# A change to a kernel

A Trainium2 kernel in raw Bass. Each change is traced through the code before it is run; then its result is given, and at the end why.

## The inputs

The reference program's inputs, by name, type and shape:

~~~text
L0_attn_x: float32 [32, 512, 256]
L0_attn_Wq: float32 [256, 256]
L0_attn_bq: float32 [256]
L0_attn_Wk: float32 [256, 256]
L0_attn_bk: float32 [256]
L0_attn_Wv: float32 [256, 256]
L0_attn_bv: float32 [256]
L0_attn_Wo: float32 [256, 256]
L0_attn_bo: float32 [256]
L0_ffn_ln_gamma: float32 [256]
L0_ffn_ln_beta: float32 [256]
L0_ffn_fc1_q: int32 [256, 1024]
L0_ffn_fc1_scales: float32 [2, 1024]
L0_ffn_fc1_bias: float32 [1024]
L0_ffn_fc2_q: int32 [1024, 256]
L0_ffn_fc2_scales: float32 [8, 256]
L0_ffn_fc2_bias: float32 [256]
~~~

## The kernel

This version passes the check below. Parts that the changes do not touch are left out, as marked.

~~~python
from contextlib import ExitStack
import concourse.bass as bass
from concourse import mybir
import numpy as np
F32 = mybir.dt.float32
F32R = mybir.dt.float32r
I32 = mybir.dt.int32
ALU = mybir.AluOpType
ACT = mybir.ActivationFunctionType
P = 128
EPS = 1e-5
class Event:
    def __init__(self, sem, per, step=1, early=0):
        self.sem, self.per, self.step, self.early = sem, per, step, early
    def done(self, instruction):
        return instruction.then_inc(self.sem, self.step)
    def value(self, batch, k):
        return (batch + self.early) * (self.per * self.step) + (k + 1) * self.step
class Waiter:
    def __init__(self, engine, i):
        self.engine, self.i, self.known = engine, i, {}
# ... lines 22 to 24 left out
    def need(self, event, shift=0, k=None):
        k = event.per - 1 if k is None else k
        if self.known.get((id(event), shift), -1) >= k:
            return
        self.known[(id(event), shift)] = k
        value = event.value(self.i + shift, k)
        if not isinstance(value, int) or value > 0:
            self.engine.wait_ge(event.sem, value)
def build(nc, x, wq_t, bq, wk_t, bk, wv_t, bv, wo_t, bo, gamma, beta, q1, sc1, b1, q2, sc2, b2, out):
    B, S, D = x.shape
    F = q1.shape[1]
    HEADS = 16
    HD = D // HEADS
    C = S // P
    T = D // P
    HT = HEADS // T
# ... lines 41 to 46 stand in the diff
    assert D == 2 * P and S == 4 * P and HD == 16 and G1 == T and G2 == FT
    x_v = x.rearrange("b (c p) d -> b p c d", p=P)
    out_v = out.rearrange("b (c p) d -> b p c d", p=P)
    with ExitStack() as ctx:
        def sb(name, shape, dtype=F32):
            return ctx.enter_context(nc.sbuf_tensor(name, shape, dtype))
        def bank(name):
            return ctx.enter_context(nc.psum_tensor(name, [P, 512], F32))
        def sem(name):
            return ctx.enter_context(nc.semaphore(name))
        w_hi = {n: sb(f"w{n}_hi", [P, T, D], F32R) for n in "qkvo"}
        w_lo = {n: sb(f"w{n}_lo", [P, T, D], F32R) for n in "qkvo"}
        w1_q = sb("w1_q", [P, T, F], F32R)
        w2_hi, w2_lo = sb("w2_hi", [P, FT, D], F32R), sb("w2_lo", [P, FT, D], F32R)
# ... lines 61 to 67 stand in the diff
        minus_half = sb("minus_half", [P, C])
        bias_qk = sb("bias_qk", [P, 2, T])
        bias_qkm = sb("bias_qkm", [P, 2, T])
        bias_qk1 = sb("bias_qk1", [P, 2, T])
        scale_1 = sb("scale_1", [P, T, FT])
        bias_1 = sb("bias_1", [P, FT])
        beta_w1 = sb("beta_w1", [P, T, FT])
        bias_1in = sb("bias_1in", [P, FT])
        gamma_c, beta_c, bv_c = sb("gamma_c", [P, T]), sb("beta_c", [P, T]), sb("bv_c", [P, T])
        bias_o = sb("bias_o", [P, D])
        bias_2 = sb("bias_2", [P, D])
        x_in = sb("x_in", [P, C, D])
        xb = sb("xb", [P, C, D])
        x_hat = sb("x_hat", [P, C, D])
        xt_hi, xt_lo = sb("xt_hi", [P, T, S], F32R), sb("xt_lo", [P, T, S], F32R)
# ... lines 83 to 100 stand in the diff
        ve1, rstd1 = sb("ve1", [P, C]), sb("rstd1", [P, C])
        tiny = sb("tiny", [P, 6, C])
        stage_qkvo = {n: t for n, t in zip("qkvo", (phi_q, phi_k, k_tok, x1))}
        half_w2 = [P, FT // 2, D]
# ... lines 105 to 107 left out
        w1_i = [staged(probs[t][:, :, :]) for t in range(T)]
        w2_i = [v_pad[:, 2 * n:2 * n + 2, :, :, :].rearrange("p c r a x -> p (c r a x)").rearrange("p (g n) -> p g n", n=D)
                for n in range(2)]
        sc2_b = [staged(silu_f[:, 2 * n:2 * n + 2, :], half_w2) for n in range(2)]
        w2_f = [hn2, res]
        num = [bank(f"num{t}") for t in range(T)]
        state_acc = bank("state_acc")
        sc = [bank(f"sc{r}") for r in range(2)]
        ring = [bank(f"ring{n}") for n in range(3)]
        USES = ["v1", "ht0", "ht1", "f1a", "f1b", "f2a", "f2b", "f3a", "rb0", "f3b", "rb1", "f4a", "f4b",
                "f5a", "f5b", "f6a", "f6b", "f7a", "f7b", "xt0", "xt1", "k0", "q0", "z0", "z1", "wo0", "wo1"]
        NEXT_USES = {"xt0", "xt1", "k0", "q0"}
# ... lines 120 to 126 stand in the diff
            return state_acc[:, n:n + HT]
        def ring_bank(use):
            return BORROWED[use] if use in BORROWED else ring[USES.index(use) % 3]
        def ev(name, per, **more):
            return Event(sem(name), per, **more)
        load = ev("load", 1, step=16)
        ln1_st = ev("ln1_st", 1)
        ln1_mv = ev("ln1_mv", 1)
        ln1_ve = ev("ln1_ve", 1)
        ln1_r = ev("ln1_r", 1)
        xhat = ev("xhat", 1)
        e_xb = ev("e_xb", 1)
        xt_pe, xt_h, xt_l = ev("xt_pe", T), ev("xt_h", T), ev("xt_l", T)
        qk_pe, qk_exp, qk_clip, phi = ev("qk_pe", 2 * T), ev("qk_exp", 2 * T), ev("qk_clip", 2 * T), ev("phi", 2 * T)
        v_pe, v_sb = ev("v_pe", C // 2), ev("v_sb", C)
# ... lines 142 to 147 stand in the diff
        masked = [ev(f"masked{r}", len(VE_MASKS[r])) for r in range(2)]
        copied, po_masked = ev("copied", len(POOL_MASKS)), ev("po_masked", len(POOL_MASKS))
        def need_masked(w, u, r):
            if u in VE_MASKS[r]:
                w.need(masked[r], 0, VE_MASKS[r].index(u))
            else:
                w.need(po_masked, 0, POOL_MASKS.index(u))
        upd_pe, snap = ev("upd_pe", C - 1), ev("snap", C - 1)
        av_pe = ev("av_pe", U)
        den_pe, rden, rspread, rb_pe, rb_sb = ev("den_pe", 1), ev("rden", 1), ev("rspread", 1), ev("rb_pe", T), ev("rb_sb", T)
        attn, at_h, at_l = ev("attn", T), ev("at_h", T), ev("at_l", T)
        wo_pe, e_x1 = ev("wo_pe", C // 2), ev("e_x1", C // 2)
        ln2_v = ev("ln2_v", 7)
        ln2_p = ev("ln2_p", 2)
        e_hn2 = ev("e_hn2", C)
        F_ = dict(early=1)
        e_hn, res_a, e_res = ev("e_hn", 1, **F_), ev("res_a", 1, **F_), ev("e_res", 1, **F_)
        ht_pe, ht_h, ht_l = ev("ht_pe", T, **F_), ev("ht_h", T, **F_), ev("ht_l", T, **F_)
        f_pe = ev("f_pe", T * FT, **F_)
        f_a, f_b = ev("f_a", FT, **F_), ev("f_b", FT, **F_)
        silu, sh, sl = ev("silu", FT, **F_), ev("sh", FT, **F_), ev("sl", FT, **F_)
        z_pe, e_out = ev("z_pe", C // 2, **F_), ev("e_out", C // 2, **F_)
        store = ev("store", 2, step=16, **F_)
        Waiter.idle = sem("idle")
        p_const, p_bias, p_dma = sem("p_const"), sem("p_bias"), sem("p_dma")
        p_wdma = {n: sem(f"p_wdma_{n}") for n in ("k", "q", "v", "o", "1", "2")}
        p_split_a, p_split_v, p_v, p_pe = sem("p_split_a"), sem("p_split_v"), sem("p_v"), sem("p_pe")
        LAST_READ = {
            "v1": (v_sb, 3), "ht0": (ht_l, 0), "ht1": (ht_l, 1), "rb0": (rb_sb, 0),
            "rb1": (rb_sb, 1), "z0": (e_out, 0), "z1": (e_out, 1), "wo0": (e_x1, 0), "wo1": (e_x1, 1),
            "xt0": (xt_l, 0), "xt1": (xt_l, 1), "k0": (phi, 0), "q0": (phi, 1),
        } | {f"f{j}{ab}": ((f_a, f_b)["ab".index(ab)], j) for j in range(FT) for ab in "ab"}
        def batch_shift(use):
            return -1 if use in FFN_USES else 1 if use in NEXT_USES else 0
        def free_bank(w, use, present):
            if use == "v0":
# ... lines 184 to 193 stand in the diff
            while True:
                earlier = m < 0
                other = USES[m % len(USES)]
                shift = batch_shift(other) - earlier
                exists = other in present or (earlier and not (isinstance(w.i, int) and w.i + shift >= B))
                if USES.index(other) % 3 == USES.index(use) % 3 and exists:
# ... lines 200 to 203 left out
        def pe_split3(e, target, pairs):
            n = 0
            for (lh, ll), (rh, rl) in pairs:
                for a, b in ((lh, rh), (lh, rl), (ll, rh)):
                    last = e.matmul(target, a, b, start=(n == 0), stop=(n == 3 * len(pairs) - 1))
                    n += 1
# ... lines 210 to 216 stand in the diff
            last = pe_split3(e, qk_bank("kq".index(n), m)[:, :], [
                ((w_hi[n][:, t, cols], w_lo[n][:, t, cols]), (xt_hi[:, t, :], xt_lo[:, t, :])) for t in range(T)])
            qk_pe.done(last)
        def pe_tokens(e, w, n, lhs, use, present, event):
            free_bank(w, use, present)
            for h in range(2):
                toks = slice((2 * int(use[-1]) + h) * P, (2 * int(use[-1]) + h + 1) * P)
                last = pe_split3(e, ring_bank(use)[:, h * D:(h + 1) * D], [
                    ((lhs[0][:, t, toks], lhs[1][:, t, toks]), (w_hi[n][:, t, :], w_lo[n][:, t, :])) for t in range(T)])
            event.done(last)
        def pe_transposes(e, w, src, t, use, present, event, chunk_ready=None):
            free_bank(w, use, present)
            for c in range(C):
                if chunk_ready:
                    chunk_ready(c)
                last = e.transpose(ring_bank(use)[:, c * P:(c + 1) * P], src[:, c, t * P:(t + 1) * P], ident[:, :])
            event.done(last)
        def pe_iteration(e, i, A, Fn, N):
            w = Waiter(e, i)
            present = {u for u in USES if (Fn if u in FFN_USES else N if u in NEXT_USES else A)}
# ... lines 237 to 243 left out
            def fc1(j):
# ... lines 245 to 248 left out
                for t in range(T):
                    use = f"f{j}{'ab'[t]}"
                    free_bank(w, use, present)
                    e.matmul(ring_bank(use)[:, :], w1_q[:, t, cols], gt_hi[:, t, :], start=True, stop=False)
                    f_pe.done(e.matmul(ring_bank(use)[:, :], w1_q[:, t, cols], gt_lo[:, t, :], start=False, stop=True))
            def fc2(c):
                if not Fn:
                    return
                w.need(sh, -1)
                w.need(sl, -1)
                n, h = divmod(c, 2)
                if h == 0:
                    free_bank(w, f"z{n}", present)
                toks = slice(c * P, (c + 1) * P)
                last = pe_split3(e, ring_bank(f"z{n}")[:, h * D:(h + 1) * D], [
                    ((s_hi[:, j, toks], s_lo[:, j, toks]), (w2_hi[:, j, :], w2_lo[:, j, :])) for j in range(FT)])
                if h:
                    z_pe.done(last)
            def k_transposes(n):
                w.need(phi, 0, 2)
                free_bank(w, f"kt{n}", present)
                for h in range(2):
                    for t in range(T):
                        c = 2 * n + h
                        last = e.transpose(ring_bank(f"kt{n}")[:, (h * T + t) * P:(h * T + t + 1) * P],
                                           phi_k[:, t, c * P:(c + 1) * P], ident[:, :])
# ... lines 275 to 297 stand in the diff
                if c:
                    w.need(snap, 0, c - 1)
                    e.matmul(num[t][:, c * P:(c + 1) * P], state[:, (c - 1) % 2, t, :], phi_q[:, t, c * P:(c + 1) * P],
                             start=False, stop=False, skip_group_check=True)
            def update_state(c):
# ... lines 303 to 307 left out
                for t in range(T):
                    last = e.matmul(state_acc[:, t * P:(t + 1) * P], k_tok[:, c, t * P:(t + 1) * P],
                                    v_pad[:, c, t * HT // 2:(t + 1) * HT // 2, 0:4:3, :],
                                    start=False, stop=True, skip_group_check=True)
                upd_pe.done(last)
            def values(u):
                c, t = divmod(u, T)
                for r in range(2):
                    need_masked(w, u, r)
                w.need(v_sb, 0, c)
                if c == 0:
                    w.need(phi, 0)
# ... lines 320 to 344 left out
            def project_kq(m):
                if N:
                    w.need(xt_l, 1)
                    pe_projection(e, w, "k", m, 1, present)
                    pe_projection(e, w, "q", m, 1, present)
# ... lines 350 to 362 left out
            if A:
# ... lines 364 to 367 left out
            if A:
                scores(1)
                values(0)
            for u in range(2, U):
                if u < 7:
                    fc1(u + 1)
                if A and 2 <= u < 2 + T:
                    spread_reciprocals(u - 2)
                if A:
# ... lines 377 to 379 left out
                if u == 6 and N:
                    x_transposes()
                if A:
# ... lines 383 to 398 stand in the diff
            return probs[u % 2][:, r * HV:(r + 1) * HV, :]
        def mask_half(e, w, u, r):
            w.need(sc_pe, 0, u)
            if u >= 2:
                w.need(av_pe, 0, u - 2)
            else:
                w.need(av_pe, -1)
            masked[r].done(e.tensor_tensor(
                half_probs(u, r), sc[r][:, :].rearrange("p (h q) -> p h q", h=HV),
                causal[:, None, :].to_broadcast([P, HV, P]), ALU.mult))
        def ve_norm_x(e, w, s):
# ... lines 410 to 418 left out
            ln1_ve.done(e.tensor_scalar(ve1[:, :], mv1[:, :, 1], EPS, None, ALU.add))
        def ve_x_hat(e, w, s, c):
            w.need(ln1_r, s)
            w.need(xt_pe, s - 1)
            last = e.tensor_scalar(x_hat[:, c, :], x_in[:, c, :], mv1[:, c, 0:1], rstd1[:, c:c + 1],
                                   ALU.subtract, ALU.mult)
            if c == C - 1:
                xhat.done(last)
        def ve_lo(e, w, bank_, hi, lo, t, hi_event, shift, event):
            w.need(hi_event, shift, t)
            event.done(e.tensor_tensor(lo[:, t, :], bank_, hi[:, t, :].bitcast(F32), ALU.subtract))
        def ve_iteration(e, i, A, Fn, N, preparation=(None, None, None)):
            w = Waiter(e, i)
            def features(n, s):
                m, is_q = n // 2, n % 2
                w.need(qk_exp, s, n)
                w.need(av_pe, s - 1, U - T + m)
                dst = phi_q if is_q else phi_k
                phi.done(e.scalar_tensor_tensor(
                    out=dst[:, m, :], in0=qk_bank(is_q, m)[:, :], scalar=bias_qk1[:, 1 - is_q, m:m + 1],
                    in1=clip[:, n % 2, :], op0=ALU.add, op1=ALU.max))
            def next_features(n):
                if N:
# ... lines 442 to 458 stand in the diff
                w.need(f_a, -1, j)
                w.need(f_pe, -1, T * j + 1)
                slot = silu_f[:, j % SLOTS, :]
                f_b.done(e.scalar_tensor_tensor(out=slot, in0=ring_bank(f"f{j}b")[:, :], scalar=scale_1[:, 1, j:j + 1],
                                                in1=slot, op0=ALU.mult, op1=ALU.add))
            def mask(u):
                for r in range(1 if u in POOL_MASKS else 2):
                    mask_half(e, w, u, r)
            def snapshot(c):
                w.need(upd_pe, 0, c)
                if c >= 2:
                    w.need(av_pe, 0, T * c - 1)
                else:
                    w.need(av_pe, -1)
                snap.done(e.tensor_tensor(state[:, c % 2, :, :], state_acc[:, 0:T * P].rearrange("p (t f) -> p t f", t=T),
                                          head_ones[:, None, :].to_broadcast([P, T, P]), ALU.mult))
            def reciprocals():
                w.need(den_pe, 0)
                rden.done(e.reciprocal(rden_tok[:, :, :, :], state_acc[:, DEN].rearrange("p (t c h) -> p t c h", t=T, c=C)))
            def final(n):
                w.need(z_pe, -1, n)
                w.need(e_res, -1)
                cs = slice(2 * n, 2 * n + 2)
                e_out.done(e.scalar_tensor_tensor(
                    out=res[:, cs, :], in0=ring_bank(f"z{n}")[:, :].rearrange("p (c d) -> p c d", c=2), scalar=0.5,
                    in1=res[:, cs, :], op0=ALU.mult, op1=ALU.add))
            if Fn:
                for t in range(T):
                    w.need(ht_h, -1, t)
# ... lines 488 to 495 stand in the diff
                mask(0)
                snapshot(0)
                reciprocals()
            if N:
# ... lines 500 to 503 left out
            if A:
                mask(1)
            for u in range(2, U):
                if u < 7:
                    ffn_sum(u + 1)
                if A:
# ... lines 510 to 512 left out
                if N and 2 <= u < 2 + C:
                    ve_x_hat(e, w, 1, u - 2)
                if Fn and 2 <= u < 2 + C:
                    c = u - 2
                    w.need(store, -2)
                    last = e.tensor_scalar(res[:, c, :], x1[:, c, :], mv2[:, c, 0:1], tiny[:, 1, c:c + 1],
                                           ALU.subtract, ALU.mult)
                    if c == C - 1:
                        e_hn.done(last)
                if N and u == 6:
                    for t in range(T):
                        ve_lo(e, w, ring_bank(f"xt{t}")[:, :], xt_hi, xt_lo, t, xt_h, 1, xt_l)
# ... lines 525 to 548 stand in the diff
                for n in range(2):
                    w.need(wo_pe, 0, n)
                    cs = slice(2 * n, 2 * n + 2)
                    e_x1.done(e.tensor_tensor(x1[:, cs, :], ring_bank(f"wo{n}")[:, :].rearrange("p (c d) -> p c d", c=2),
                                              xb[:, cs, :], ALU.add))
# ... lines 554 to 557 left out
                w.alone(ln2_v, 0, 0)
                for c in range(C):
                    last = e.bn_aggr(mv2[:, c, :], stats2[:, c, :])
# ... lines 561 to 574 stand in the diff
                w.need(ht_pe, -1)
# ... lines 576 to 588 stand in the diff
                w.need(pe_event, shift, t)
                event.done(e.activation(hi[:, t, :], ring_bank(use)[:, :], ACT.Copy))
            def ffn_scaled(j):
                if not Fn:
                    return
# ... lines 594 to 599 stand in the diff
                                      bias=bias_1[:, j:j + 1], scale=scale_1[:, 0, j:j + 1]))
            def ffn_silu(j):
                if not Fn:
                    return
                slot = silu_f[:, j % SLOTS, :]
                w.need(f_b, -1, j)
                silu.done(e.activation(slot, slot, ACT.Silu))
                w.need(silu, -1, j)
# ... lines 608 to 622 stand in the diff
                    w.need(qk_pe, s, n)
                    if n >= 2:
                        w.need(phi, s, n - 2)
                    else:
                        w.need(phi, s - 1)
                    part = clip[:, n % 2, :]
                    qk_clip.done(e.activation(part, qk_bank(is_q, m)[:, :], ACT.Relu,
                                              bias=bias_qkm[:, 1 - is_q, m:m + 1], scale=-1.0))
                    w.need(qk_clip, s, n)
                    qk_exp.done(e.activation(part, part, ACT.Exp, scale=-1.0))
            if Fn:
                for t in range(T):
                    w.need(wo_pe, -1)
                    w.need(ht_pe, -1, t)
                    ht_h.done(e.activation(gt_hi[:, t, :], ring_bank(f"ht{t}")[:, :], ACT.Copy,
                                           scale=gamma_c[:, t:t + 1]))
            if A:
                for c in range(C):
                    w.need(v_pe, 0, c // 2)
                    if c == 0:
                        w.need(av_pe, -1)
                    h = c % 2
                    v_sb.done(e.activation(
                        v_pad[:, c, :, 0:4:3, :],
                        ring_bank(f"v{c // 2}")[:, h * D:(h + 1) * D].rearrange("p (r a x) -> p r a x", a=2, x=HD),
                        ACT.Copy))
            if A:
                for n in range(2):
                    w.need(kt_pe, 0, n)
                    w.need(upd_pe, -1)
                    kt_sb.done(e.activation(k_tok[:, 2 * n:2 * n + 2, :],
                                            ring_bank(f"kt{n}")[:, :].rearrange("p (c d) -> p c d", c=2), ACT.Copy))
# ... lines 655 to 658 left out
            if A:
                w.need(rden, 0)
                rspread.done(e.activation(qk[:, :, :].rearrange("p t (c h x) -> p (t c h) x", c=C, x=HD),
                                          rden_tok[:, :, :, :].rearrange("p t c h -> p (t c h)")[:, :, None]
                                          .to_broadcast([P, U * HT, HD]), ACT.Copy))
            ffn_silu(1)
# ... lines 665 to 672 stand in the diff
                    w.need(av_pe, 0, u - 2)
                    copied.done(e.activation(half_probs(u, 1), sc[1][:, :].rearrange("p (h q) -> p h q", h=HV), ACT.Copy))
            for j in range(3, FT - 1):
# ... lines 676 to 680 left out
            copy_scores(FT - 2)
            ffn_scaled(FT - 1)
            if N:
# ... lines 684 to 686 left out
            ffn_silu(FT - 2)
            ffn_silu(FT - 1)
            if N:
                e.activation(table_warm[:, 0:1], ones[:, 0:1], ACT.Exp)
                exponentials(0, 1)
            def attention_hi(t):
# ... lines 693 to 706 stand in the diff
        def po_norm(e, w, s):
            w.need(ln1_ve, s)
            w.need(xhat, s - 1)
            ln1_r.done(e.tensor_tensor(rstd1[:, :], ve1[:, :], minus_half[:, :], ALU.pow))
        def po_xb(e, w, s):
            w.need(load, s)
            w.need(e_x1, s - 1)
            if isinstance(w.i, int) and w.i < 0:
                e.wait_ge(p_v, V_W2)
                e.memset(v_pad[:, :, :, :, :], 0.0).then_inc(p_const, 1)
                e.wait_ge(p_v, V_BIAS_O)
            e_xb.done(e.tensor_tensor(xb[:, :, :], x_in[:, :, :], bias_o[:, None, :].to_broadcast([P, C, D]), ALU.add))
        def po_iteration(e, i, A, Fn, N):
            w = Waiter(e, i)
            def ffn_lo(j):
# ... lines 722 to 725 left out
                sl.done(e.tensor_tensor(s_lo[:, j, :], silu_f[:, j % SLOTS, :], s_hi[:, j, :].bitcast(F32), ALU.subtract))
            if N:
# ... lines 728 to 730 left out
            for j in range(2, FT):
                if A and j in POOL_MASKS:
                    w.need(copied, 0, POOL_MASKS.index(j))
                    po_masked.done(e.tensor_tensor(half_probs(j, 1), half_probs(j, 1),
                                                   causal[:, None, :].to_broadcast([P, HV, P]), ALU.mult))
                ffn_lo(j)
            if Fn:
                w.need(e_hn, -1)
                res_a.done(e.tensor_tensor(res[:, :, :], x1[:, :, :], res[:, :, :], ALU.add))
                w.need(res_a, -1)
# ... lines 741 to 751 stand in the diff
                w.need(ln2_v, 0, 5)
                ln2_p.done(e.tensor_tensor(tiny[:, 4, :], tiny[:, 3, :], minus_half[:, :], ALU.pow))
            if N:
                for t in range(T):
# ... lines 756 to 768 stand in the diff
                    cs = slice(2 * n, 2 * n + 2)
                    store.done(e.dma_start(out_v[i - 1][:, cs, :], res[:, cs, :]))
                if N2 and n == 0:
                    sp_load(e, w, 2, i + 2)
# ... lines 773 to 778 left out
        def early(e, *events):
            for v in events:
                e.sem_inc(v.sem, v.per * v.step)
# ... lines 782 to 784 left out
        V_W2, V_W1, V_BIAS_O, V_BIAS_2 = 3, 4, 5, 6
        CONSTS = 6 + 6 + 1 + 1
        def stage_of(n):
            return stage_qkvo[n][:, 0:T, 0:D]
        @block.sync
        def _(e):
            e.dma_start(x_in[:, :, :], x_v[0]).then_inc(load.sem, 16)
            src = {"q": wq_t, "k": wk_t, "v": wv_t, "o": wo_t}
            for n in WORDER:
                e.dma_start(stage_of(n), src[n].rearrange("(t p) n -> p t n", p=P)).then_inc(p_wdma[n], 16)
            for n in range(2):
                e.dma_start(w2_i[n].bitcast(I32), q2[n * F // 2:(n + 1) * F // 2, :].rearrange("(g p) n -> p g n", p=P))\
                    .then_inc(p_wdma["2"], 16)
                e.dma_start(sc2_b[n],
                            sc2[n * FT // 2:(n + 1) * FT // 2, :].rearrange("(a g) n -> a g n", a=1)
                            .to_broadcast([P, FT // 2, D])).then_inc(p_wdma["2"], 16)
            for t in range(T):
                e.dma_start(w1_i[t].bitcast(I32), q1[t * P:(t + 1) * P, :]).then_inc(p_wdma["1"], 16)
# ... lines 803 to 808 stand in the diff
            sp_iteration(e, B - 2, True, True, True, False)
            sp_iteration(e, B - 1, True, True, False, False)
            sp_iteration(e, B, False, True, False, False)
            e.wait_ge(store.sem, store.value(B - 1, 1))
        @block.scalar
        def _(e):
            with nc.allow_non_contiguous_dma("small bias vectors, a feature per partition"):
                for dst, src in ((bias_qk[:, 0, :], bq), (bias_qk[:, 1, :], bk)):
                    e.dma_start(dst, src.rearrange("(t p) -> p t", p=P)).then_inc(p_bias, 16)
                for dst, src in ((bv_c[:, :], bv), (beta_c[:, :], beta), (gamma_c[:, :], gamma), (bias_1in[:, :], b1),
                                 *((scale_1[:, t, :], sc1[t]) for t in range(T))):
                    e.dma_start(dst, src.rearrange("(t p) -> p t", p=P)).then_inc(p_dma, 16)
            e.dma_start(bias_o[:, :], bo.rearrange("(a d) -> a d", a=1).to_broadcast([P, D])).then_inc(p_dma, 16)
            e.dma_start(bias_2[:, :], b2.rearrange("(a d) -> a d", a=1).to_broadcast([P, D])).then_inc(p_dma, 16)
            for n in WORDER:
                e.wait_ge(p_wdma[n], 16)
                e.activation(w_hi[n][:, :, :], stage_of(n), ACT.Copy).then_inc(p_split_a, 1)
            early(e, ht_h, silu, sh, f_a)
            e.wait_ge(p_v, 2)
            ac_iteration(e, -1, False, False, True)
            e.wait_ge(p_const, CONSTS)
            e.wait_ge(p_v, V_W2)
            for n in range(2):
                e.activation(w2_hi[:, n * FT // 2:(n + 1) * FT // 2, :], w2_f[n][:, :, :], ACT.Copy)\
# ... lines 833 to 835 left out
        def _(e):
            for tile_, value in ((ident, 0.0), (head_ones, 1.0), (causal, 1.0), (head_one, 1.0)):
                e.memset(tile_[:], value).then_inc(p_const, 1)
            e.memset(ones[:, :], 1.0).then_inc(p_const, 1)
            e.memset(minus_half[:, :], -0.5).then_inc(p_const, 1)
            e.wait_ge(p_const, 6)
            n = 6
            def select(ap, compare, base, pattern, mult, fill):
                nonlocal n
                e.affine_select(out=ap, in_=ap, compare_op=compare, fill=fill, base=base, pattern=pattern,
                                channel_multiplier=mult).then_inc(p_const, 1)
                n += 1
                e.wait_ge(p_const, n)
            select(ident[:, :], ALU.not_equal, 0, [[-1, P]], 1, 1.0)
            blocks = head_ones[:, :].rearrange("p (h x) -> p h x", x=HD)
            select(blocks, ALU.is_ge, 0, [[-HD, HT], [0, HD]], 1, 0.0)
            select(blocks, ALU.is_ge, HD - 1, [[HD, HT], [0, HD]], -1, 0.0)
# ... lines 853 to 859 stand in the diff
        @block.vector
        def _(e):
            def weights_lo(names):
                for n in names:
                    e.wait_ge(p_split_a, WORDER.index(n) + 1)
                    e.tensor_tensor(w_lo[n][:, :, :], stage_of(n), w_hi[n][:, :, :].bitcast(F32), ALU.subtract)\
                        .then_inc(p_split_v, 1)
            def projections():
                weights_lo("kq")
                e.wait_ge(p_bias, 16 * 2)
                e.tensor_scalar(bias_qk1[:, :, :], bias_qk[:, :, :], 1.0, None, ALU.add).then_inc(p_v, 1)
                e.tensor_scalar(bias_qkm[:, :, :], bias_qk[:, :, :], -1.0, None, ALU.mult).then_inc(p_v, 1)
            def ffn_weights():
                e.wait_ge(p_wdma["2"], 16 * 4)
                for n in range(2):
                    last = e.scalar_tensor_tensor(out=w2_f[n][:, :, :], in0=w2_i[n].bitcast(I32), scalar=-128.0,
                                                  in1=sc2_b[n], op0=ALU.add, op1=ALU.mult)
                last.then_inc(p_v, 1)
                e.wait_ge(p_wdma["1"], 16 * T)
                for t in range(T):
                    last = e.tensor_scalar(w1_q[:, t, :], w1_i[t].bitcast(I32), -128.0, None, ALU.add)
                last.then_inc(p_v, 1)
            early(e, ht_l, f_b, e_out, e_hn)
            ve_iteration(e, -1, False, False, True, (projections, lambda: weights_lo("vo"), ffn_weights))
            e.wait_ge(p_pe, 1)
            e.tensor_tensor(bias_o[:, :], sc[0][:, 0:D], bias_o[:, :], ALU.add).then_inc(p_v, 1)
            e.tensor_scalar(bias_2[:, :], bias_2[:, :], 0.5, None, ALU.mult).then_inc(p_v, 1)
            e.wait_ge(p_pe, 2)
            e.tensor_tensor(beta_w1[:, :, :], sc[1][:, 0:T * FT].rearrange("p (t j) -> p t j", t=T), scale_1[:, :, :],
                            ALU.mult).then_inc(p_v, 1)
            e.wait_ge(p_v, V_BIAS_2 + 1)
            e.tensor_tensor(beta_w1[:, 0, :], beta_w1[:, 0, :], beta_w1[:, 1, :], ALU.add).then_inc(p_v, 1)
            e.wait_ge(p_v, V_BIAS_2 + 2)
            e.tensor_tensor(bias_1[:, :], beta_w1[:, 0, :], bias_1in[:, :], ALU.add).then_inc(p_v, 1)
            for n in range(2):
                e.wait_ge(p_split_a, len(WORDER) + 1 + n)
                rows = slice(n * FT // 2, (n + 1) * FT // 2)
                last = e.tensor_tensor(w2_lo[:, rows, :], w2_f[n][:, :, :], w2_hi[:, rows, :].bitcast(F32), ALU.subtract)
# ... lines 898 to 900 left out
        def _(e):
            e.wait_ge(p_const, 7)
            early(e, ht_pe, f_pe, z_pe)
            e.wait_ge(p_split_v, 2)
            pe_iteration(e, -1, False, False, True)
            e.wait_ge(p_dma, 16 * DMAS)
            for t in range(T):
                last = e.matmul(sc[0][:, 0:D], bv_c[:, t:t + 1].to_broadcast([P, P]), stage_of("o")[:, t, :],
                                start=(t == 0), stop=(t == T - 1))
            last.then_inc(p_pe, 1)
            e.wait_ge(p_v, V_W1)
            for t in range(T):
                for j in range(FT):
                    last = e.matmul(sc[1][:, t * FT + j:t * FT + j + 1], w1_q[:, t, j * P:(j + 1) * P].bitcast(F32),
                                    beta_c[:, t:t + 1], start=True, stop=True)
            last.then_inc(p_pe, 1)
            e.wait_ge(p_v, V_BIAS_2 + 1)
            e.wait_ge(p_split_v, len(WORDER))
            run(e, pe_iteration)
_INS = ["x", "wq_t", "bq", "wk_t", "bk", "wv_t", "bv", "wo_t", "bo", "gamma", "beta", "q1", "sc1", "b1", "q2", "sc2", "b2"]
# ... lines 921 to 940 left out
~~~

## The check

Each version is built for the chip and then run in the instruction-level simulator with its race detector on. The run must end, and the outputs must be finite and agree with the reference within bounds. A version can fail by a data race, a semaphore race, a deadlock, NaN or inf, wrong values, a read of memory that it has not written, or a refusal by the build. The simulator fills memory that was never written with NaN and refuses most reads of bytes that still belong to an earlier tile.

## Change 1, to the kernel above

~~~diff
--- before.py
+++ after.py
@@ -41,6 +41,8 @@
     FT = F // P
     HALF = P // 2
     U = C * T
+    PAIRS = HT // 2
+    ROWS = 6 * HD
     HV = HT // 2
     G1, G2 = sc1.shape[0], sc2.shape[0]
     SLOTS = 4
@@ -61,7 +63,6 @@
         ident = sb("ident", [P, P])
         head_ones = sb("head_ones", [P, P])
         causal = sb("causal", [P, P])
-        head_col = sb("head_col", [P, HV])
         head_one = sb("head_one", [P, HT])
         ones = sb("ones", [P, 1])
         table_warm = sb("table_warm", [P, 1])
@@ -83,18 +84,19 @@
         clip = sb("clip", [P, 2, S])
         phi_q, phi_k = sb("phi_q", [P, T, S]), sb("phi_k", [P, T, S])
         qk = sb("qk", [P, T, S])
-        rden_tok, rden_f = sb("rden_tok", [P, T, C, HT]), sb("rden_f", [P, T, S])
-        qh_hi, qh_lo = sb("qh_hi", [P, T, HV, S], F32R), sb("qh_lo", [P, T, HV, S], F32R)
-        k_hi, k_lo = sb("k_hi", [P, T, S], F32R), sb("k_lo", [P, T, S], F32R)
+        rden_tok = sb("rden_tok", [P, T, C, HT])
+        k_stack, q_stack = sb("k_stack", [ROWS, T, PAIRS, S], F32R), sb("q_stack", [ROWS, T, PAIRS, 2, S], F32R)
         k_tok = sb("k_tok", [P, C, D])
         v_pad = sb("v_pad", [P, C, HT * T // 2, 4, HD])
         probs = [sb(f"probs{n}", [P, HT, P]) for n in range(2)]
         state = sb("state", [P, 2, T, P])
         gt_hi, gt_lo = sb("gt_hi", [P, T, S], F32R), sb("gt_lo", [P, T, S], F32R)
         x1 = sb("x1", [P, C, D])
-        hn2 = sb("hn2", [P, C, D])
+        hn2 = x_hat
         res = sb("res", [P, C, D])
         silu_f = sb("silu_f", [P, SLOTS, S])
+        k_hi, k_lo = (silu_f[:, n * T:(n + 1) * T, :] for n in range(2))
+        q_hi, q_lo = (tile_[:, :, :].rearrange("p h q -> p (h q)").rearrange("p (t s) -> p t s", t=T) for tile_ in probs)
         s_hi, s_lo = sb("s_hi", [P, FT, S], F32R), sb("s_lo", [P, FT, S], F32R)
         stats1, stats2 = sb("stats1", [P, C, 6]), sb("stats2", [P, C, 6])
         mv1, mv2 = sb("mv1", [P, C, 2]), sb("mv2", [P, C, 2])
@@ -120,7 +122,7 @@
         BORROWED = {"v0": state_acc, "kt0": sc[0], "kt1": sc[1], "f0a": num[0], "f0b": num[1]}
         FFN_USES = {"ht0", "ht1", "z0", "z1"} | {f"f{j}{ab}" for j in range(FT) for ab in "ab"}
         def qk_bank(is_q, m):
-            return num[is_q] if m else ring_bank("kq"[is_q] + "0")
+            return sc[is_q] if m else ring_bank("kq"[is_q] + "0")
         DEN = slice(T * P, T * P + U * HT)
         def den_acc(t, c):
             n = T * P + (t * C + c) * HT
@@ -142,6 +144,7 @@
         kt_pe, kt_sb = ev("kt_pe", C // 2), ev("kt_sb", C // 2)
         kcum, qkcum = ev("kcum", T), ev("qkcum", T)
         e_kh, e_kl, e_qh, e_ql = ev("e_kh", T), ev("e_kl", T), ev("e_qh", T), ev("e_ql", T)
+        k_moved, q_moved = ev("k_moved", 1, step=16 * 3 * PAIRS), ev("q_moved", 1, step=16 * 3 * HT)
         sc_pe = ev("sc_pe", U)
         POOL_MASKS = (2, 3, 4, 5)
         VE_MASKS = [range(U), [u for u in range(U) if u not in POOL_MASKS]]
@@ -184,10 +187,10 @@
                 w.need(snap, -1)
                 return
             if use in ("kt0", "kt1"):
-                w.need(masked[int(use[-1])], -1)
+                w.need(phi, 0, 2 + int(use[-1]))
                 return
             if use in ("f0a", "f0b"):
-                w.need(*((phi, 0, 3) if "v1" in present else (attn, -1)))
+                w.need(attn, -1, "ab".index(use[-1]))
                 return
             n = USES.index(use)
             m = n - 1
@@ -210,7 +213,7 @@
             return last
         def pe_projection(e, w, n, m, s, present):
             if m:
-                w.need(attn, s - 1)
+                w.need(masked["kq".index(n)], s - 1)
             else:
                 free_bank(w, n + "0", present)
             cols = slice(m * P, (m + 1) * P)
@@ -275,23 +278,20 @@
                 kt_pe.done(last)
             def scores(u):
                 c, t = divmod(u, T)
-                w.need(e_kl, 0, t)
                 if u == 0:
                     w.need(kt_sb, 0)
+                    w.need(k_moved, 0)
+                    w.need(q_moved, 0)
                 toks = slice(c * P, (c + 1) * P)
-                for n, (ks, qs) in enumerate(((k_hi, qh_hi), (k_lo, qh_hi), (k_hi, qh_lo))):
-                    if n == 0:
-                        w.need(e_qh, 0, t)
-                    if n == 2:
-                        w.need(e_ql, 0, t)
-                    for r in range(2):
-                        if r and u - 1 in POOL_MASKS:
-                            w.need(copied, 0, POOL_MASKS.index(u - 1))
-                        elif u:
-                            need_masked(w, u - 1, r)
-                        half = slice(r * HALF, (r + 1) * HALF)
-                        last = e.matmul(sc[r][:, :], ks[half, t, toks], qs[half, t, :, toks],
-                                        start=(n == 0), stop=(n == 2))
+                for r in range(2):
+                    if r and u - 1 in POOL_MASKS:
+                        w.need(copied, 0, POOL_MASKS.index(u - 1))
+                    elif u:
+                        need_masked(w, u - 1, r)
+                    for n in range(2):
+                        pair = 2 * r + n
+                        last = e.matmul(sc[r][:, 2 * n * P:2 * (n + 1) * P], k_stack[:, t, pair, toks],
+                                        q_stack[:, t, pair, :, toks], start=True, stop=True)
                 sc_pe.done(last)
             def from_state(u):
                 c, t = divmod(u, T)
@@ -383,16 +383,16 @@
                     from_state(u - 1)
                     values(u - 1)
             project_kq(0)
-            fc2(0)
             if A:
                 from_state(U - 1)
                 values(U - 1)
+            project_kq(1)
+            fc2(0)
             fc2(1)
             if A:
                 w.need(at_l)
                 for n in range(2):
                     pe_tokens(e, w, "o", (gt_hi, gt_lo), f"wo{n}", present, wo_pe)
-            project_kq(1)
             fc2(2)
             fc2(3)
         def half_probs(u, r):
@@ -442,17 +442,13 @@
                     features(n, 1)
             def cumulate(t, s):
                 w.need(phi, s, 2 * t)
-                w.need(rb_pe, s - 1)
+                w.need(at_h, s - 1, t)
                 kcum.done(e.tensor_tensor_scan(qk[:, t, :], ones[:, 0:1].to_broadcast([P, S]), phi_k[:, t, :], 0.0,
                                                ALU.mult, ALU.add))
             def split_lo(t, s):
-                w.need(sc_pe, s - 1, U - T + t)
                 w.need(e_qh, s, t)
-                for v in range(HV):
-                    last = e.scalar_tensor_tensor(
-                        out=qh_lo[:, t, v, :], in0=phi_q[:, t, :], scalar=head_col[:, v:v + 1],
-                        in1=qh_hi[:, t, v, :].bitcast(F32), op0=ALU.mult, op1=ALU.subtract)
-                e_ql.done(last)
+                w.need(av_pe, s - 1)
+                e_ql.done(e.tensor_tensor(q_lo[:, t, :].bitcast(F32R), phi_q[:, t, :], q_hi[:, t, :], ALU.subtract))
             def ffn_sum(j):
                 if not Fn:
                     return
@@ -488,8 +484,6 @@
                     ht_l.done(e.scalar_tensor_tensor(
                         out=gt_lo[:, t, :], in0=ring_bank(f"ht{t}")[:, :], scalar=gamma_c[:, t:t + 1],
                         in1=gt_hi[:, t, :].bitcast(F32), op0=ALU.mult, op1=ALU.subtract))
-            if A:
-                split_lo(1, 0)
             ffn_sum(0)
             ffn_sum(1)
             if A:
@@ -525,24 +519,30 @@
             def attention(t):
                 w.need(rb_sb, 0, t)
                 w.need(av_pe, 0, U - T + t)
-                attn.done(e.tensor_tensor(rden_f[:, t, :], num[t][:, :], rden_f[:, t, :], ALU.mult))
+                attn.done(e.tensor_tensor(qk[:, t, :], num[t][:, :], qk[:, t, :], ALU.mult))
             if A:
                 attention(0)
             if preparation[1]:
                 preparation[1]()
             next_features(0)
+            if A:
+                ve_lo(e, w, qk[:, 0, :], gt_hi, gt_lo, 0, at_h, 0, at_l)
             next_features(1)
+            if A:
+                attention(1)
             if preparation[2]:
                 preparation[2]()
-            if A:
-                ve_lo(e, w, rden_f[:, 0, :], gt_hi, gt_lo, 0, at_h, 0, at_l)
-                attention(1)
-                ve_lo(e, w, rden_f[:, 1, :], gt_hi, gt_lo, 1, at_h, 0, at_l)
+            if N:
+                split_lo(0, 1)
+            if A:
+                ve_lo(e, w, qk[:, 1, :], gt_hi, gt_lo, 1, at_h, 0, at_l)
+            next_features(2)
+            next_features(3)
+            if N:
+                split_lo(1, 1)
+                cumulate(0, 1)
             if Fn:
                 final(0)
-            if N:
-                split_lo(0, 1)
-                cumulate(0, 1)
             if A:
                 w.need(e_xb)
                 w.need(e_res, -1)
@@ -561,14 +561,14 @@
                 ln2_v.done(last)
                 w.need(ln2_v, 0, 1)
                 ln2_v.done(e.tensor_scalar(tiny[:, 0, :], mv2[:, :, 1], EPS, None, ALU.add))
-                next_features(2)
+                if N:
+                    cumulate(1, 1)
                 w.need(ln2_p, 0, 0)
                 ln2_v.done(e.tensor_tensor(tiny[:, 2, :], tiny[:, 1, :], tiny[:, 1, :], ALU.mult))
                 w.need(ln2_v, 0, 3)
                 ln2_v.done(e.tensor_tensor(tiny[:, 2, :], tiny[:, 2, :], mv2[:, :, 1], ALU.mult))
                 w.need(ln2_v, 0, 4)
                 ln2_v.done(e.tensor_scalar(tiny[:, 3, :], tiny[:, 2, :], EPS, None, ALU.add))
-                next_features(3)
                 w.need(ln2_p, 0, 1)
                 ln2_v.done(e.tensor_tensor(tiny[:, 5, :], tiny[:, 4, :], tiny[:, 1, :], ALU.mult))
                 w.need(ln2_v)
@@ -576,13 +576,10 @@
                 for c in range(C):
                     e_hn2.done(e.tensor_scalar(hn2[:, c, :], x1[:, c, :], mv2[:, c, 0:1], tiny[:, 5, c:c + 1],
                                                ALU.subtract, ALU.mult))
-            else:
-                next_features(2)
-                next_features(3)
+            elif N:
+                cumulate(1, 1)
             if Fn:
                 final(1)
-            if N:
-                cumulate(1, 1)
         def ac_iteration(e, i, A, Fn, N):
             w = Waiter(e, i)
             def transposed_hi(use, t, pe_event, hi, shift, event):
@@ -594,6 +591,8 @@
                 w.need(f_pe, -1, T * j)
                 if j >= SLOTS:
                     w.need(sl, -1, j - SLOTS)
+                elif A:
+                    w.need(k_moved, 0)
                 else:
                     w.need(sl, -2)
                 f_a.done(e.activation(silu_f[:, j % SLOTS, :], ring_bank(f"f{j}a")[:, :], ACT.Identity,
@@ -608,15 +607,15 @@
                 w.need(z_pe, -2)
                 sh.done(e.activation(s_hi[:, j, :], slot, ACT.Copy))
             def k_split_hi(t, s):
-                w.need(sc_pe, s - 1, U - T + t)
+                if isinstance(i, int) and i < 0:
+                    e.wait_ge(p_v, V_W1)
+                w.need(sl, s - 2)
                 w.need(phi, s, 2 * t)
-                e_kh.done(e.activation(k_hi[:, t, :], phi_k[:, t, :], ACT.Copy))
-            def q_split_hi(t, s, heads=range(HV)):
+                e_kh.done(e.activation(k_hi[:, t, :].bitcast(F32R), phi_k[:, t, :], ACT.Copy))
+            def q_split_hi(t, s):
                 w.need(phi, s, 2 * t + 1)
-                for v in heads:
-                    last = e.activation(qh_hi[:, t, v, :], phi_q[:, t, :], ACT.Copy, scale=head_col[:, v:v + 1])
-                if v == HV - 1:
-                    e_qh.done(last)
+                w.need(av_pe, s - 1)
+                e_qh.done(e.activation(q_hi[:, t, :].bitcast(F32R), phi_q[:, t, :], ACT.Copy))
             def exponentials(t, s):
                 for n in (2 * t, 2 * t + 1):
                     m, is_q = n // 2, n % 2
@@ -665,8 +664,7 @@
             def reciprocals_out(t):
                 if A:
                     w.need(rb_pe, 0, t)
-                    w.need(at_l, -1, t)
-                    rb_sb.done(e.activation(rden_f[:, t, :], ring_bank(f"rb{t}")[:, :], ACT.Copy))
+                    rb_sb.done(e.activation(qk[:, t, :], ring_bank(f"rb{t}")[:, :], ACT.Copy))
             def copy_scores(u):
                 if A and u in POOL_MASKS:
                     w.need(sc_pe, 0, u)
@@ -693,14 +691,13 @@
                 if A:
                     w.need(attn, 0, t)
                     w.need(f_pe, -1)
-                    at_h.done(e.activation(gt_hi[:, t, :], rden_f[:, t, :], ACT.Copy))
+                    at_h.done(e.activation(gt_hi[:, t, :], qk[:, t, :], ACT.Copy))
             attention_hi(0)
             if N:
                 k_split_hi(0, 1)
-                q_split_hi(0, 1, range(HV // 2))
             attention_hi(1)
             if N:
-                q_split_hi(0, 1, range(HV // 2, HV))
+                q_split_hi(0, 1)
                 exponentials(1, 1)
                 k_split_hi(1, 1)
                 q_split_hi(1, 1)
@@ -741,11 +738,10 @@
                 e_res.done(e.tensor_tensor(res[:, :, :], res[:, :, :], bias_2[:, None, :].to_broadcast([P, C, D]), ALU.add))
             def split_lo(t, s):
                 w.need(e_kh, s, t)
-                w.need(sc_pe, s - 1, U - T + t)
-                e_kl.done(e.tensor_tensor(k_lo[:, t, :], phi_k[:, t, :], k_hi[:, t, :].bitcast(F32), ALU.subtract))
+                e_kl.done(e.tensor_tensor(k_lo[:, t, :].bitcast(F32R), phi_k[:, t, :], k_hi[:, t, :], ALU.subtract))
             if N:
                 split_lo(0, 1)
-                po_xb(e, w, 1)
+                split_lo(1, 1)
             if A:
                 w.need(ln2_v, 0, 2)
                 ln2_p.done(e.tensor_tensor(tiny[:, 1, :], tiny[:, 0, :], minus_half[:, :], ALU.pow))
@@ -756,13 +752,35 @@
                     w.need(kcum, 1, t)
                     w.need(phi, 1, 2 * t + 1)
                     qkcum.done(e.tensor_tensor(qk[:, t, :], qk[:, t, :], phi_q[:, t, :], ALU.mult))
-                split_lo(1, 1)
+                po_xb(e, w, 1)
         def sp_load(e, w, s, batch):
             w.need(xhat, s - 1)
             w.need(e_xb, s - 1)
             load.done(e.dma_start(x_in[:, :, :], x_v[batch]))
+        def sp_stack_k(e, w, s):
+            w.need(sc_pe, s - 1)
+            w.need(e_kh, s)
+            w.need(e_kl, s)
+            for pair in range(PAIRS):
+                rows = slice(2 * HD * pair, 2 * HD * (pair + 1))
+                for n, part in enumerate((k_hi, k_lo, k_hi)):
+                    e.dma_start(k_stack[2 * HD * n:2 * HD * (n + 1), :, pair, :].bitcast(F32), part[rows, :, :])\
+                        .then_inc(k_moved.sem, 16)
+        def sp_stack_q(e, w, s):
+            w.need(e_qh, s)
+            w.need(e_ql, s)
+            for head in range(HT):
+                pair, odd = divmod(head, 2)
+                rows = slice(HD * head, HD * (head + 1))
+                for n, part in enumerate((q_hi, q_hi, q_lo)):
+                    first = HD * (2 * n + odd)
+                    e.dma_start(q_stack[first:first + HD, :, pair, odd, :].bitcast(F32), part[rows, :, :])\
+                        .then_inc(q_moved.sem, 16)
         def sp_iteration(e, i, A, Fn, N, N2):
             w = Waiter(e, i)
+            if N:
+                sp_stack_k(e, w, 1)
+                sp_stack_q(e, w, 1)
             for n in range(2):
                 if Fn:
                     w.need(e_out, -1, n)
@@ -803,6 +821,8 @@
             early(e, store)
             w = Waiter(e, -1)
             sp_load(e, w, 2, 1)
+            e.wait_ge(p_const, CONSTS - 1)
+            sp_iteration(e, -1, False, False, True, False)
             sp_iteration(e, 0, True, False, True, True)
             with e.Fori(1, B - 2) as i:
                 sp_iteration(e, i, True, True, True, True)
@@ -853,7 +873,7 @@
             select(head_one[:, :], ALU.is_ge, 0, [[-HD, HT]], 1, 0.0)
             select(head_one[:, :], ALU.is_ge, HD - 1, [[HD, HT]], -1, 0.0)
             select(causal[:, :], ALU.is_ge, 0, [[1, P]], -1, 0.0)
-            e.tensor_tensor(head_col[:, :], head_one[:, 0:HV], head_one[:, HV:HT], ALU.add).then_inc(p_const, 1)
+            e.memset(q_stack[:, :, :, :, :].bitcast(F32), 0.0).then_inc(p_const, 1)
             early(e, res_a, e_res, sl)
             po_iteration(e, -1, False, False, True)
             run(e, po_iteration)
~~~

### Trace

1. Inventory, in diff order.
 - Sizes: PAIRS=4, ROWS=96. `head_col` goes.
 - Buffers: `rden_f`, `qh_*` and the own `k_hi/k_lo` go. `k_stack` and `q_stack` come. `hn2` aliases `x_hat`, `k_hi/k_lo` alias `silu_f`, `q_hi/q_lo` alias `probs`.
 - `qk_bank` for m=1 moves from `num` to `sc`.
 - Events `k_moved` and `q_moved` appear.
 - `free_bank` for kt0/kt1 and f0a/f0b, and the wait in `pe_projection` for m=1, change.
 - `scores` uses stacked operands. `project_kq(1)` moves earlier.
 - VE: `cumulate`, `split_lo` and `attention` change, and the tail order is new.
 - ACT: `k_split_hi`, `q_split_hi`, `rb_sb` and `at_h` change.
 - Pool: both k splits come first, `po_xb` last, with a `q_stack` memset as a constant.
 - SP: stacking DMAs, and an iteration for i=-1.

2. Space per partition. Removed: 16384·2 (`qh`), 4096·2 (`k`), 4096 (`rden_f`), 4096 (`hn2`) = 49152, plus 16 for `head_col`. Added: `k_stack` 2·4·512·4=16384 and `q_stack` 2·4·2·512·4=32768 = 49152. The total does not grow.

3. Semaphore counts. `sp_stack_k` issues 4·3=12 DMAs, 192 increments, and the step is 16·3·4=192. `sp_stack_q` issues 8·3=24, 384 increments, and the step is 16·3·8=384. Each wait is for the full batch count, which is what the Trainium skill's DMA page asks ("only the full 16 means all data landed"). Counts agree.

4. Stacked arithmetic. Pair p has k rows 32p..32p+31 placed at rows 0, 32 and 64 as hi, lo, hi. q for head 2p+odd goes to 16(2n+odd) as hi, hi, lo. Head 0 gives q rows 0, 32, 64 and head 7 gives 16, 48, 80 in pair 3. The products are hi·hi, lo·hi, hi·lo. Unwritten rows are zero through `e.memset(q_stack...)`, constant 13, and SP waits `CONSTS - 1` = 13. Output columns are 256n..256n+255 of `sc[r]`, heads 4r+2n and 4r+2n+1, matching the mask's layout. Correct.

5. Do the aliases clash with staging in the prologue? `w1_i` sits in `probs` and `sc2_b` in `silu_f`. `k_split_hi` at i=-1 has `e.wait_ge(p_v, V_W1)`, p_v=4, after both conversions on VE. `q_split_hi` follows on ACT, and VE's `q_lo` write waits `e_qh`. Closed. `w2_f[0]` is now `x_hat`: VE writes it in `preparation[2]`, after features(0) and (1), whose `qk_exp` implies PE had passed the x transposes. Closed.

6. `hn2`/`x_hat` in a middle trip: hn2 is written after `next_features(3)`, so the next batch's transposes are finished. Next trip, `ve_x_hat` comes after `w.need(ht_h, -1, t)`, for which ACT had waited `ht_pe`. Closed both ways.

7. SP order: could it deadlock? In the prologue `sp_load(e, w, 2, 1)` needs batch 0's `e_xb`, from Pool's last item. That needs kcum, phi and p_v=5. VE reaches p_v=5 after its iteration and `p_pe` 1. None of these wait on a stacked DMA. Only `scores` and `f_a` do, in iteration 0 and later. No cycle.

8. m=1 projection in `sc`, middle trip i: k waits `masked[0]` and q `masked[1]` for all of batch i. For u=2..5 `sc[1]` was read by ACT, and `scores(u+1)` waited `copied`. Next trip kt0 (`sc[0]`) waits phi index 2 and kt1 (`sc[1]`) phi index 3, the last readers of those banks. f0a/f0b wait `attn` -1, the last read of `num`. All covered in the loop.

9. m=1 projection, first trip i=-1. `w.need(masked[..], 0)` gives (-1)·8+8=0, no wait, harmless as nothing was there. PE writes `sc[0]` with k m=1 and `sc[1]` with q m=1. The order after the change is `project_kq(0)`, `project_kq(1)`, then `fc2(0..3)`, which return at `if not Fn`. The `wo` part is under `if A`. PE therefore leaves `pe_iteration(e, -1, ...)` with no wait after these matmuls.

10. What does PE issue next? `e.wait_ge(p_dma, 16 * DMAS)`, then `e.matmul(sc[0][:, 0:D], ..., start=(t == 0), ...)`. p_dma counts ACT's small parameter loads and says nothing of `phi` or `qk_clip`. Who still has to read `sc[0]`? ACT: `qk_clip.done(e.activation(part, qk_bank(is_q, m)...))` for n=2. VE: features(2), `in0=qk_bank(0, 1)`. Does an earlier PE wait imply them? They come after `qk_pe` index 2, made by the very matmuls of step 9, so no earlier wait can.

11. How late are the readers? ACT in iteration -1 runs `k_split_hi(0, 1)` with its wait for p_v=4, then `q_split_hi`, then `exponentials(1, 1)`. VE reaches p_v=4 only in `preparation[2]`, after the w2 and w1 DMAs, and features(2) comes after that. PE's bias matmul waits only for p_dma, so nothing holds it behind them, and columns 0..255 of batch 0's k m=1 projection can be overwritten before ACT's Relu reads them. Before the change these banks were `num`, untouched by the bias folding.

12. `sc[1]` in the same stretch: PE waits `p_v >= V_W1`, then writes `sc[1][:, t*FT+j]`. features(3) is issued on VE after that increment and ACT's clip n=3 also starts after it. The wait releases PE before both readers, so this pair is unordered as well. The waits `V_BIAS_2 + 1` and `p_split_v` come after the matmuls and cannot help. The PSUM page of the Trainium skill says a TensorE write against a ScalarE or VectorE access to the same bank and quadrant collides, and that semaphores must guard by bank.

13. Remaining places: `qk` is reused for reciprocals. `cumulate` waits `at_h` of the old batch and, on VE, comes after `split_lo(1, 1)`, whose wait for `e_qh` (ACT had waited for the last `phi`) covers the `ve_lo` that read `qk[:, t]`. `k_stack` is rewritten after `sc_pe`. `q_stack` is moved after `sp_stack_k`'s waits on the same SP stream. These close.

14. Weighing: the loop is guarded, and the riskiest aliasing closes. The prologue's bias matmuls into `sc[0]` and `sc[1]` are ordered against no reader of the m=1 projections. This holds on every schedule, as no semaphore path exists. Wrong values would be a consequence, but the forecast is that the race detector reports the unordered PSUM access first.

Verdict before the run: it fails with a data race (chance of passing: 4 in 100).

### Result

The version failed with a data race.

~~~text
PsumBankConflict: PSUM bank conflict (core 0): Activation READ(sc0) and the earlier PE WRITE(sc0) both use PSUM bank 3, partitions 0-31, and nothing orders them: the earlier instruction is PE instruction #34 and engine Activation is only synchronized with PE instructions through #26.
Prior Instruction I-1677 :  PE Matmult out=[dt.float32@sc0_set:[[512, 128], [1, 256]]] in=[dt.float32@x1_set+256:[[1024, 128], [1, 256]], dt.float32@bv_c_set+1:[[2, 128], [0, 128]]] start_tensor_calc=False stop_tensor_calc=True tile_size=(128, 128) tile_position=(0, 0)  update:S[p_pe]++1
Current Instruction I-337 : ACT Activation wait:S[qk_pe]>=3 out=[dt.float32@clip_set:[[1024, 128], [1, 512]]] in=[dt.float32@sc0_set:[[512, 128], [1, 512]], dt.float32@bias_qkm_set+3:[[4, 128], [1, 1]], -1, 0] func=ActivationFunctionType.Relu  update:S[qk_clip]++1
~~~

## Trying a fix

Steps 9 to 12 found it. The prior instruction, PE's bias matmul I-1677 with `p_pe`++1, writes `sc0` columns 0..255; the current one, I-337, is ACT's clip n=2 (`qk_pe`>=3) reading that bank. PE #34 is that matmul; ACT is ordered only through #26. Steps 11 and 12 cover the other reads.

~~~diff
--- before.py
+++ after.py
@@ -924,4 +924,5 @@
             e.wait_ge(p_split_v, 2)
             pe_iteration(e, -1, False, False, True)
+            e.wait_ge(phi.sem, phi.value(0, 2 * T - 1))
             e.wait_ge(p_dma, 16 * DMAS)
             for t in range(T):
~~~

The value is 4, the last `phi` of batch 0. `features(2)` and `features(3)` follow their `qk_exp`, hence both clips, so all readers of both banks are finished. VE reaches them before it waits for `p_pe`, and no earlier wait of VE or ACT needs the bias matmuls, so no cycle appears. Batch 1's increments need later PE work, so the count is safe. No space is added. A fault hidden in the stacking or in left-out lines remains the main risk. Chance of passing: 82 in 100.

The patched version passed the check.

The run confirms that one wait orders both PSUM banks and causes no deadlock; the patched version was not run on a chip. It cures the fault and keeps the change whole. It orders slightly more than the fault needs: the matmuls into `sc[0]` also wait for the clip n=3 and `features(3)`, which read `sc[1]`. A wait for 3 would do there, with 4 needed before `sc[1]`. No other printed place needs mending.

## Why change 1 failed

The rule is that two engines on one PSUM bank and quadrant must be ordered, whichever columns they touch. It comes from the message and the Trainium skill's PSUM page. Before the change, separate banks protected these lines.

A chip could be harmed too: that page gives a collision error for accesses that overlap in time. Even without such overlap, a `start` matmul that comes before the readers overwrites part of the unread projection.

The trace in hindsight. Steps 9 to 12 decided it, and they hold: the m=1 projections leave no wait behind them on PE, and neither `p_dma` nor p_v=4 stands for their readers. The recount gives 49152 bytes removed for large buffers and added, 192 and 384 increments, 14 constants with the `q_stack` memset as 13th, and a first-trip wait value of 0, as in the trace. Step 9's sum is the one for `masked[0]`; `VE_MASKS[1]` has four entries, so `masked[1]` gives (-1)·4+4, which is also 0. Step 12's pair in `sc[1]` follows from the printed code, though the message does not name it; the patched version's wait covers it too. The pass agrees, within the simulator, with the closures of steps 5 to 8 and 13.

To carry over. When a change moves a loop buffer to other PSUM banks, check each access to those banks outside the loop, reads and writes alike, for an order against the accesses of the peeled and looped iterations by other engines. A guard such as `w.need(masked[...], s - 1)` covers only earlier readers and is empty on the first trip.
